# A change to a kernel

A Trainium2 kernel in raw Bass. Each change is traced through the code before it is run; then its result is given, and at the end why.

## The inputs

From the reference program:

~~~python
kernel_name = 'mk_seq_postln_d1_jaxref_r8_af30f6'
~~~

The reference program's inputs, by name, type and shape:

~~~text
L0_attn_x: float32 [2, 512, 256]
L0_attn_W_qkvz: float32 [256, 12288]
L0_attn_W_ba: float32 [256, 64]
L0_attn_conv_w: float32 [8192, 4]
L0_attn_dt_bias: float32 [32]
L0_attn_A_log: float32 [32]
L0_attn_norm_w: float32 [128]
L0_attn_W_out: float32 [4096, 256]
L0_ffn_Wr: float32 [256, 12]
L0_ffn_br: float32 [12]
L0_ffn_w1: float32 [12, 256, 640]
L0_ffn_b1: float32 [12, 640]
L0_ffn_w2: float32 [12, 640, 256]
L0_ffn_b2: float32 [12, 256]
L0_ffn_Wp1: float32 [256, 128]
L0_ffn_bp1: float32 [128]
L0_ffn_Wp2: float32 [128, 1]
L0_ffn_bp2: float32 [1]
~~~

## The kernel

This version passes the check below. Parts that the changes do not touch are left out, as marked.

~~~python
from contextlib import ExitStack
from dataclasses import dataclass
from typing import Callable
import concourse.bass as bass
from concourse import mybir
from concourse.alu_op_type import AluOpType as ALU
F32 = mybir.dt.float32
F16 = mybir.dt.float16
BF16 = mybir.dt.bfloat16
I32 = mybir.dt.int32
U32 = mybir.dt.uint32
ACT = mybir.ActivationFunctionType
AX = mybir.AxisListType.X
P = 128
B, S, H = 2, 512, 256
NK, NV, D = 16, 32, 128
R = NV // NK
HT = H // P
# ... lines 19 to 27 left out
E, TOPK, I = 12, 3, 640
IT = I // P
HP = H // 2
# ... lines 31 to 273 left out
def attention(nc, ins, y_tok, const, ones, ident16, zero, bank, sb, sem, experts):
    Z0 = sb("Z0", [P, U, P], F16)
    res0 = sb("res0", [P, 4, 4, P], F16)
    res1 = sb("res1", [P, 4, 4, P], BF16)
    once = sb("once", [P, 2, 4, P], F16)
    aL = sb("aL", [P, U, P], F16)
    aH = sb("aH", [P, U, P], F16)
    X0 = sb("X0", [P, U, P], F16)
    aT = sb("aT", [P, 2, 4, P])
    con = sb("con", [P, 2, B * S])
    w_qkv = sb("w_qkv", [P, HT, 4 * P])
    qkv16 = sb("qkv16", [P, 2, HT, 4 * P], F16)
    gl = sb("gl", [P, 2, 2, 4, P], F16)
    sq = sb("sq", [P, B * S])
    Y = sb("Y", [P, 2, U // 2, P // 2], F16)
    ymask = sb("ymask", [P, LEVELS, P // 2])
    unit_cols = sb("unit_cols", [P, LEVELS, P // 2], F16)
    minus16 = sb("minus16", [P, P], F16)
    lower16 = sb("lower16", [P, P], F16)
# ... lines 293 to 309 left out
    x16 = sb("x16", [P, 2, HT, B * S], F16)
    z16 = sb("z16", [P, 2, HT, R * P], F16)
    w_z = sb("w_z", [P, HT, R * P])
    zs = sb("zs", [P, U, P])
    oo = sb("oo", [P, U, P])
    oo16 = sb("oo16", [P, 4, 2, 4, P], F16)
    out16 = sb("out16", [P, 2, R, H], F16)
    w_out = sb("w_out", [P, R, H])
# ... lines 318 to 327 left out
    oT = sqo[:].rearrange("p s b r d -> p s (b r d)").bitcast(F16).rearrange("p s (k u d) -> p s k u d", k=2, u=4)
    w_ba = rh[:].rearrange("p b r d -> p (b r d)")[:, 0:HT * 2 * NV].rearrange("p (a n) -> p a n", a=HT)
    logg_half = once[:].rearrange("p g u t -> p (g u t)")
    xT = Z[:].rearrange("p u t -> p (u t)").rearrange("p (a t) -> p a t", a=HT)
# ... lines 332 to 383 left out
    def half16(x):
        return x.bitcast(F16).rearrange("p (u t) -> p u t", u=8)
# ... lines 386 to 395 left out
    def sync(sp):
# ... lines 397 to 400 left out
        def load(n, par, which):
            if which == "qkv":
# ... lines 403 to 408 left out
            elif which == "z":
# ... lines 410 to 416 left out
        def load_rest(n, par, which):
            if n or which != "qkv":
                load(n, par, which)
# ... lines 420 to 460 left out
    def tensor(pe):
        mm, turn = nc.tensor.matmul, nc.tensor.transpose
# ... lines 463 to 469 left out
        def gate_rows(b):
            for m in range(b * CH, (b + 1) * CH):
                for a in range(HT):
                    last = mm(bank[:, GATE_BANKS[0], m * 64:(m + 1) * 64], xT[:, a, m * P:(m + 1) * P], w_ba[:, a, :],
                              start=(a == 0), stop=(a == HT - 1))
# ... lines 475 to 489 left out
        def proj(n, par, t):
# ... lines 491 to 495 left out
            for b in range(B):
                if n == i == 0:
                    pe.wait_ge(x16_low, b + 1)
                for a in range(HT):
                    for k, (w, x) in enumerate(PARTS):
                        last = mm(bank[:, b], qkv16[:, w, a, t * P:(t + 1) * P], x16[:, x, a, b * S:(b + 1) * S],
                                  start=(a == k == 0), stop=(a == HT - 1 and k == len(PARTS) - 1))
# ... lines 503 to 547 left out
        def start(n, par, g):
            pe.wait_ge(aH_ready, 4 * n + g + 1)
            out = take(n, "st", g)
            for j in range(4):
                at = slice(j * P, (j + 1) * P)
                last = mm(out[:, at], aH[:, 4 * g + j], ident16[:], start=True, stop=True)
            filled(last, "st", g)
        def turn_start(n, par, h):
            is_free(pe, n, ("st", 2 * h), ("st", 2 * h + 1), taking=("x0", h))
            out = half16(take(n, "x0", h))
            for j in range(8):
                last = turn(out[:, j], X0[:, 8 * h + j], ident16[:])
# ... lines 560 to 587 left out
        def residual(n, par, g):
# ... lines 589 to 591 left out
            for j in range(4):
# ... lines 593 to 595 left out
                last = mm(out[:, at], minus16[:], ident16[:], start=False, stop=True)
# ... lines 597 to 604 left out
        def finish_z(n, par, g):
            is_free(pe, n, ("res", g), ("once", g), taking=("Z", g))
            out = take(n, "Z", g)
            for j in range(4):
# ... lines 609 to 612 left out
                last = mm(out[:, at], ident16[:], Z0[:, u], start=False, stop=True)
            filled(last, "Z", g)
        def z(n, par, i):
# ... lines 616 to 618 left out
            for j in range(2):
                m = 2 * i + j
                for a in range(HT):
                    for k, (x, w) in enumerate(PARTS):
                        last = mm(out[:, j * 256:(j + 1) * 256], x16[:, x, a, m * P:(m + 1) * P], z16[:, w, a, :],
                                  start=(a == k == 0), stop=(a == HT - 1 and k == len(PARTS) - 1))
# ... lines 625 to 664 left out
        def output(n, par, g):
# ... lines 666 to 669 left out
            for j in range(2):
                for r in range(R):
                    for i, (o, w) in enumerate(PARTS):
                        last = mm(out[:, j * H:(j + 1) * H], oT[:, g % 2, o, 2 * j + r], out16[:, w, r, :],
# ... lines 674 to 680 left out
    def scalar(act):
# ... lines 682 to 694 left out
        def gate_powers():
            act.wait_ge(gate_step, 13)
            for which in (GAMMA, KAPPA, TOTAL):
                if which == KAPPA:
                    src = kappa_arg
                else:
                    src = bank[:, GATE_BANKS[which == GAMMA], 0:256].rearrange("p (n u) -> p n u", n=NK)
                do(gates[:, :, which].rearrange("p n m r -> p n (m r)"), src, ACT.Exp).then_inc(gate_step, 1)
        high_x(0)
        def split(n, par, which):
            if which == "qkv":
# ... lines 706 to 709 left out
            elif which == "z":
# ... lines 711 to 856 left out
    def vector(dve):
# ... lines 858 to 863 left out
        def second_half():
            low_x(1)
            dve.wait_ge(const_in, 16)
            nc.vector.tensor_copy(ident16[:], ident)
# ... lines 868 to 912 left out
        def split(n, par, which):
            if which == "qkv":
# ... lines 915 to 917 left out
            elif which == "z":
# ... lines 919 to 936 left out
        def gate_copy(n, par, _):
# ... lines 938 to 1045 left out
            is_full(dve, n, ("op", g))
            dst = acc[:, 2 * g:2 * g + 2].rearrange("p m h -> p (m h)")
            freed(stt(out=dst, in0=at_bank("op", g), scalar=1.0 / SCALE, in1=dst, op0=ALU.mult, op1=ALU.add),
                  "op", g)
            if n == NK - 1:
                is_free(dve, n, ("op", g))
                experts.normalise(dve, g)
        run(dve, {"split": split, "tap": tap, "gc": gate_copy, "norm": norm, "tok": tok, "kk": products,
                  "aT": factor, "st": start, "y": y_level, "p": p_level, "res": residual, "ks": ks, "su": su,
                  "pdl": pdl, "sum": sum_squares, "weigh": weigh, "op": output},
            then={("split", "qkv"): second_half, ("tap", 1): gate_terms, ("tok", 1): gate_args})
    def gpsimd(pool):
        tt = nc.gpsimd.tensor_tensor
        nc.gpsimd.memset(zero[:], 0.0).then_inc(cleared, 1)
        nc.gpsimd.memset(floor[:], P * EPS)
        nc.gpsimd.memset(half[:], -0.5).then_inc(rso_ready, 1)
        pool.wait_ge(rso_ready, 1)
        pool.wait_ge(const_in, 16)
        def norm(n, par, t):
            pool.wait_ge(ss_ready, n + 1)
            is_free(pool, n, ("tok", 0, 1), ("tok", 1, 1))
            tt(rs[:], ss[:], floor[:], ALU.add).then_inc(rs_sum, 1)
            pool.wait_ge(rs_sum, n + 1)
            tt(rs[:], rs[:], half[:, 0:M], ALU.pow).then_inc(rs_ready, 1)
        def decay_operand(n, par, g):
            pool.wait_ge(gc_ready, n + 1)
            is_full(pool, n, ("decay", g - 2) if g >= 2 else ("decay", g + 2, 1))
            for k, which in enumerate((LOGG_HIGH, LOGG_LOW)):
                last = tt(gl[:, g % 2, k].rearrange("p (m r) d -> p m r d", m=2),
                          upper.unsqueeze(1).unsqueeze(1).broadcast_to([P, 2, R, P]),
                          gc[:, par, which, 2 * g:2 * g + 2].unsqueeze(3).broadcast_to([P, 2, R, P]), ALU.mult)
            last.then_inc(gl_ready, 1)
        def weights(n, par, g):
            is_free(pool, n, ("decay", g), ("kk", g))
            is_full(pool, n, ("pdl", 2 * (g % 2) + 1, 2))
            tt(pT[:, par, 4 * g:4 * g + 4].rearrange("p (m r) d -> p m r d", m=2),
               kkm[:, g % 2, :, 1].unsqueeze(2).broadcast_to([P, 2, R, P]), decay[:, g % 2], ALU.mult)\
                .then_inc(p_ready, 1)
        def unit_part(n, par, g):
            pool.wait_ge(aT_ready, 4 * n + g + 1)
            nc.gpsimd.affine_select(out=aT[:, g % 2], in_=aT[:, g % 2], pattern=[[0, 4], [1, P]], base=0,
                                    channel_multiplier=-1, compare_op=ALU.not_equal, fill=1.0)\
                .then_inc(unit_ready, 1)
        def low_part(n, par, g):
            pool.wait_ge(aH_ready, 4 * n + g + 1)
            tt(aL[:, 4 * g:4 * g + 4], aT[:, g % 2], aH[:, 4 * g:4 * g + 4], ALU.subtract).then_inc(aL_ready, 1)
        def decayed_keys(n, par, c):
            if c == 0:
                pool.wait_ge(gc_ready, n + 1)
            is_free(pool, n, ("tok", 1))
            is_full(pool, n, ("su", c - 2) if c >= 2 else ("su", 2 - c, 1))
            tt(kd[:, c % 2],
               k_tok[:, par].rearrange("p (b c) d -> p b c d", b=B)[:, :, c].unsqueeze(2)
               .broadcast_to([P, B, R, P]),
               gc[:, par, KAPPA].rearrange("p (b c) r -> p b c r", b=B)[:, :, c].unsqueeze(3)
               .broadcast_to([P, B, R, P]), ALU.mult).then_inc(kd_ready, 1)
        def low_outputs(n, par, g):
            pool.wait_ge(oo_high, 4 * n + g + 1)
            tt(oo16[:, g, 1], oo[:, 4 * g:4 * g + 4], oo16[:, g, 0], ALU.subtract).then_inc(oo_low, 1)
        def power(n, par, _):
            pool.wait_ge(sum_done, 5 * n + 5)
            if after(n, 1):
                pool.wait_ge(gated, 4 * n)
            tt(rso[:], sso[:], half[:], ALU.pow).then_inc(rso_ready, 1)
        run(pool, {"sq1": norm, "gl": decay_operand, "pT": weights, "unit": unit_part, "aL": low_part, "kd": decayed_keys,
                   "low": low_outputs, "power": power})
    return sync, tensor, scalar, vector, gpsimd
SPARSE = (TOPK * B * S + E * (P - 1)) // P
DYN = SPARSE - E
W = HT * I
IOTA, TOKEN = slice(0, P), slice(P, P + M)
ROW, SPARE = slice(P + M, P + M + 1), slice(P + M + 1, P + M + 2)
BOUND = slice(P + M + 2, P + 2 * M + 1)
FIRST_SLOT, EXTRA_SLOT = slice(P + 2 * M + 1, P + 2 * M + 1 + E), slice(P + 2 * M + 1 + E, P + 2 * M + 1 + 2 * E)
INDEX = P + 2 * M + 1 + 2 * E
GB, XB, OB = 4, 8, 4
HIGHS, LOWS = (2, 1, 1, 2, 1, 2, 1, 2, 2), (2, 2, 1, 2, 1, 2, 2, 1, 2, 2, 1)
PARTS_A, PARTS_B = range(0, 2), range(2, IT)
LOGIT_BANK, POS_BANK, COUNT_BANK, ID_BANK = 3, 5, 4, 6
TURN_BANKS = (0, 1)
H_BANKS = ((0, 1), (2, 3))
WIDE_BANKS = (0, 3)
O_BANKS = (6, 7)
GATE_BANK, BIAS_BANKS, ROW_BANK = 5, (4, 5), 4
POOL_BANKS = ((0, 1), (2, 3))
HIDDEN_BANK, PHI_BANK = 4, 5
@dataclass
class Experts:
    load_early: Callable
    load_next: Callable
    load: Callable
    load_late: Callable
    high: Callable
    low: Callable
    normalise: Callable
    sync: Callable
    tensor: Callable
    scalar: Callable
    vector: Callable
    gpsimd: Callable
    zeroed: object
    clear_rows: list
def feed_forward(nc, ins, y, const, ones, ident16, bank, out_dram, sb, sem):
    wts = sb("wts", [P, E, 2, 2, W], F16)
    spare_w = sb("spare_w", [P, 2 * W])
    iota16 = sb("iota16", [P, P], F16)
    stats = sb("stats", [P, M, 6])
    mv = sb("mv", [P, M, 2])
    rstd = sb("rstd", [P, M])
    power = sb("power", [P, M])
    means = sb("means", [P, CH])
    index = sb("index", [P, INDEX])
    b1p = sb("b1p", [P, E, IT])
    wr = sb("wr", [P, HT, E])
    br = sb("br", [P, E])
    before = sb("before", [P, E, E])
    b1e = sb("b1e", [E, I])
    b2 = sb("b2", [E, H])
    b2_16 = sb("b2_16", [E, 2, H], F16)
    wp2 = sb("wp2", [P, 1])
    bp1 = sb("bp1", [P, 1])
    bp2 = sb("bp2", [P, 1])
    strict16 = sb("strict16", [P, P], F16)
    ones16 = sb("ones16", [P, P], F16)
    b1s = sb("b1s", [P, E, IT])
    b1d = sb("b1d", [P, IT, DYN])
    top = sb("top", [P, M])
    rtop = sb("rtop", [P, M])
    tile_f = sb("tile_f", [P, DYN])
    tile_i = sb("tile_i", [P, DYN], I32)
    gsh = sb("gsh", [P, SPARSE])
    sums = sb("sums", [P, 2, E])
    share = sb("share", [P, E])
    extra = sb("extra", [P, E])
    first_of = sb("first_of", [P, E])
    gidx = sb("gidx", [P, SPARSE], I32)
    sidx = sb("sidx", [P, SPARSE], I32)
    pooled = sb("pooled", [P, HT, B])
    pr1 = sb("pr1", [P, B])
    phi = sb("phi", [P, B])
    y_room = sb("y_room", [P, 2 * W])
    room = sb("room", [P, 2 * W])
    hot = sb("hot", [P, 4 * I])
    xg = sb("xg", [P, GB, 2 * H], F16)
    xT = sb("xT", [P, XB, 2 * HT, P], F16)
    osb = sb("osb", [P, OB, H])
    logit = sb("logit", [P, M, E])
    prob = sb("prob", [P, M, E])
    best = sb("best", [P, M, 8])
    bestx = sb("bestx", [P, M, 8], U32)
    ew = sb("ew", [P, M, TOPK])
    pick = sb("pick", [P, TOPK, M, E])
    prod = sb("prod", [P, TOPK, M, E])
    weigh = sb("weigh", [P, M, E])
    sel16 = sb("sel16", [P, M, E], F16)
    slot_f = sb("slot_f", [P, TOPK, M])
    slot_i = sb("slot_i", [P, 3, TOPK, M], I32)
    low_k = sb("low_k", [P, TOPK, M])
    tile_k = sb("tile_k", [P, TOPK, M])
    hi_tile = sb("hi_tile", [E, DYN])
    gate16 = sb("gate16", [P, 2, M, E], F16)
    gT16 = sb("gT16", [E, 2, B * S], F16)
    y16 = y_room[:, 0:M * H].bitcast(F16).rearrange("p (m c) -> p m c", m=M)
    wp1 = spare_w[:, B * S:B * S + HT * HP].rearrange("p (a e) -> p a e", a=HT)
    wp2w = spare_w[:, B * S + HT * HP:B * S + HT * HP + P]
    rows2 = wts[:].rearrange("p e w k i -> p e w (k i)")
    yT = room[:, 0:HT * B * S].rearrange("p (a t) -> p a t", a=HT)
    facc = room[:, 0:M * H].rearrange("p (m h) -> p m h", m=M)
    facc2 = xT[:].rearrange("p k a t -> p (k a t)").bitcast(F32)[:, 0:M * H].rearrange("p (m h) -> p m h", m=M)
    gated_b2 = y_room[:, 0:M * H].rearrange("p (m h) -> p m h", m=M)
    h32 = hot[:, 0:2 * I].rearrange("p (k i) -> p k i", k=2)
    h16 = hot[:, 2 * I:4 * I].bitcast(F16).rearrange("p (k w i) -> p k w i", k=2, w=2)
    low_hot = hot[:, 0:TOPK * M * P // 2].bitcast(F16).rearrange("p (k t) -> p k t", t=P)
    hi_hot = hot[:, TOPK * M * P // 2:TOPK * M * (P + SPARSE + 1) // 2].bitcast(F16)\
        .rearrange("p (k t) -> p k t", t=SPARSE + 1)[:, :, 0:SPARSE]
    ident, strict = const[:, 0], const[:, 1]
    y_dram = nc.dram_tensor("y_rows", (B * S, 2 * H), F16, kind="Internal").ap()
    sums_dram = [nc.dram_tensor(f"sum_rows{i}", (B * S + P, H), F32, kind="Internal").ap() for i in range(2)]
    clear_rows = [d.rearrange("(p k) (c h) -> p (k c) h", p=P, h=P)[:, k:k + 6] for d in sums_dram for k in range(0, 2 * (M + 1), 6)]
    zeroed = sem("zeroed")
    w_in = [sem(f"w_in{e}") for e in range(E)]
    wr_in, par_in, wp1_in, stored = map(sem, ("wr_in", "par_in", "wp1_in", "stored"))
    w_high, w_low = sem("w_high"), sem("w_low")
    norm_step, rstd_ready, y_ready, yT_full, yT_evac, y16_high, y16_low, y16_out = map(sem, (
        "norm_step", "rstd_ready", "y_ready", "yT_full", "yT_evac", "y16_high", "y16_low", "y16_out"))
    route, logits_full, chosen, placed, hot_low, hot_high, ids_full, slots = map(sem, (
# ... lines 1232 to 1247 left out
    def raw(e):
        if e >= E - 3:
            return (spare_w, y_room, room)[e - E + 3][:]
        return wts[:, e + 3].rearrange("p w k i -> p (w k i)").bitcast(F32)
# ... lines 1252 to 1263 left out
        at = slice(ms.start, ms.stop)
# ... lines 1265 to 1295 left out
    def part(e, w, low):
        if w:
            return wts[:, e, 1].rearrange("p w k -> p (w k)").rearrange("p (t w h) -> p t w h", t=IT, w=2)[:, :, low]
        return wts[:, e, 0, low].rearrange("p (t h) -> p t h", t=IT)
    def raw_part(e, w):
        return raw(e)[:, w * W:(w + 1) * W].rearrange("p (t h) -> p t h", t=IT)
    def high(act, e, w):
        act.wait_ge(w_in[e], 16)
        if e >= 3:
            low_done(act, e - 3, w)
# ... lines 1306 to 1310 left out
    def low_done(eng, e, w):
        eng.wait_ge(w_low, 2 * e + w + 1)
    def normalise(dve, g):
# ... lines 1314 to 1316 left out
        if g == M // 2 - 1:
            norm_apply(dve, g, rows_of(g), y_ready)
            for k in range(4):
                dve.wait_ge(y16_high, k + 1)
                nc.vector.tensor_tensor(y16[:, 2 * k:2 * k + 2, H:2 * H], y[:, 2 * k:2 * k + 2],
                                        y16[:, 2 * k:2 * k + 2, 0:H], ALU.subtract).then_inc(y16_low, 1)
    def sync(sp):
# ... lines 1324 to 1333 left out
        for j in range(SPARSE):
# ... lines 1335 to 1338 left out
            if j == E + 3:
                low_done(sp, E - 3, 1)
# ... lines 1341 to 1345 left out
                sp.dma_start(to[:, 2 * g:2 * g + 2], d[2 * g * P:(2 * g + 2) * P].rearrange("(m p) h -> p m h", p=P))\
                    .then_inc(back[g], 16)
        for m in range(M):
            if m < CH:
                sp.wait_ge(first_mixed, m + 1)
            else:
                sp.wait_ge(mixed, m - CH + 1)
            sp.dma_start(out_dram.rearrange("b (m p) h -> (b m) p h", p=P)[m], y[:, m]).then_inc(stored, 16)
        sp.wait_ge(stored, 16 * M)
    def tensor(pe):
        mm, turn = nc.tensor.matmul, nc.tensor.transpose
        def turn_rows(g):
            pe.wait_ge(y_ready, 2 * g + 2)
            if g >= 2:
                pe.wait_ge(yT_evac, g - 1)
            for j, m in enumerate(rows_of(g)):
                for a in range(HT):
                    last = turn(bank[:, TURN_BANKS[g % 2], (a * 2 + j) * P:(a * 2 + j + 1) * P],
                                y[:, m, a * P:(a + 1) * P], ident)
            last.then_inc(yT_full, 1)
        def logits(g):
            pe.wait_ge(yT_evac, g + 1)
            for m in rows_of(g):
                for a in range(HT):
                    last = mm(bank[:, LOGIT_BANK, m * E:(m + 1) * E], yT[:, a, m * P:(m + 1) * P], wr[:, a, :],
                              start=(a == 0), stop=(a == HT - 1))
            last.then_inc(logits_full, 1)
        def places():
            pe.wait_ge(chosen, 1)
            pe.wait_ge(consts_made, 3)
            for m in range(M):
                last = mm(bank[:, COUNT_BANK, 0:E], ones16[:], sel16[:, m], start=(m == 0), stop=(m == M - 1))
            last.then_inc(placed, 1)
            mine = sel16[:].rearrange("p m e -> p (m e)")
            mm(bank[:, POS_BANK, 0:M * E], strict16[:], mine, start=True, stop=False)
            for d in range(1, M):
                last = mm(bank[:, POS_BANK, d * E:M * E], ones16[:], mine[:, 0:(M - d) * E], start=False, stop=(d == M - 1))
            last.then_inc(placed, 1)
        def tokens():
            for k in range(TOPK):
                if k == 0:
                    pe.wait_ge(hot_high, 2)
                pe.wait_ge(hot_low, k + 1)
                for m in range(M):
                    at = k * M + m
                    last = mm(bank[:, ID_BANK, 0:SPARSE], low_hot[:, at], hi_hot[:, at],
                              start=(at == 0), stop=(at == TOPK * M - 1))
            last.then_inc(ids_full, 1)
        def gate_sums():
            pe.wait_ge(weighed, 1)
            mm(bank[:, COUNT_BANK, 2 * P:2 * P + M * E], ones[:], weigh[:].rearrange("p m e -> p (m e)"),
               start=True, stop=True).then_inc(shares_full, 1)
        def turn_gates(i):
            pe.wait_ge(gate_parts, 2)
            if i:
                pe.wait_ge(gT_evac, 1)
            for m in range(M):
                last = turn(bank[0:E, GATE_BANK].bitcast(F16)[:, m * P:(m + 1) * P], gate16[:, i, m, :], ident16[:])
            last.then_inc(gT_full, 1)
        def spread_biases():
            pe.wait_ge(tile_known, 2)
            pe.wait_ge(par_in, 96)
            pe.wait_ge(shares_full, 1)
            for t in range(IT):
                last = mm(bank[:, ROW_BANK, t * DYN:(t + 1) * DYN], b1e[:, t * P:(t + 1) * P], hi_tile[:], start=True, stop=True)
            last.then_inc(b1_full, 1)
        def biases(k):
            pe.wait_ge(gT_evac, 2)
            pe.wait_ge(b2_parts, 2)
            if k == 0:
                pe.wait_ge(b1_ready, 1)
            if k >= 2:
                pe.wait_ge(b_evac, k - 1)
            for j in range(2):
                m = 2 * k + j
                for i, (w, g) in enumerate(PARTS):
                    last = mm(bank[:, BIAS_BANKS[k % 2], j * H:(j + 1) * H], gT16[:, g, m * P:(m + 1) * P], b2_16[:, w],
                              start=(i == 0), stop=(i == len(PARTS) - 1))
            last.then_inc(b_full, 1)
        expert = {}
        def weights(j, which, w, at):
            if j < E:
                return wts[:, j, which, w, at]
            return wts[:, bass.ds(expert[j], 1), which, w, at].rearrange("p e i -> p (e i)")
        def both_rows(j, at):
            return rows2[:, bass.ds(expert[j], 1), 1, at].rearrange("p e i -> p (e i)")
        def first(j):
            if j < E:
                low_done(pe, j, 0)
            if j == E:
                pe.wait_ge(tile_known, 1)
                pe.wait_ge(b1_ready, 1)
            if j == E + 1:
                pe.wait_ge(b_evac, 4)
            if j >= E:
                expert[j] = pe.value_load(tile_i[0:1, j - E:j - E + 1], min_val=0, max_val=E - 1)
            pe.wait_ge(turned[j % XB], 16 * (j // XB) + 16)
            if j == E:
                pe.wait_ge(h_evac, 2 * E)
            x = xT[:, j % XB].rearrange("p (x a) t -> p a x t", x=2)
            for half, ts in enumerate((PARTS_A, PARTS_B)):
                if j >= 2:
                    pe.wait_ge(h_evac if j < E + 2 else h_sum, 2 * (j - 2) + half + 1 - (0 if j < E + 2 else 2 * E))
                for i, t in enumerate(ts):
                    for a in range(HT):
                        at = slice(a * I + t * P, a * I + (t + 1) * P)
                        if j < E:
                            for k, (w, part) in enumerate(PARTS):
                                last = mm(bank[:, H_BANKS[j % 2][half], i * P:(i + 1) * P], weights(j, 0, w, at), x[:, a, part],
                                          start=(a == k == 0), stop=(a == HT - 1 and k == len(PARTS) - 1))
                            continue
                        both = bank[:, WIDE_BANKS[j % 2] + t // 2, 2 * P * (t % 2):2 * P * (t % 2 + 1)]
                        mm(both, weights(j, 0, 0, at), x[:, a], start=(a == 0), stop=False)
                        last = mm(both[:, 0:P], weights(j, 0, 1, at), x[:, a, 0], start=False, stop=(a == HT - 1))
                last.then_inc(h_full, 1)
        def second(j):
            if j < E:
                low_done(pe, j, 1)
            if j >= 2:
                pe.wait_ge(o_evac, j - 1)
            out = bank[:, O_BANKS[j % 2]]
            for t in range(IT):
                if t in (0, PARTS_B[0]):
                    pe.wait_ge(h_low, 2 * j + (1 if t == 0 else 2))
                at = slice(2 * t * H, 2 * (t + 1) * H)
                hi, lo = (h16[:, j % 2, k, t * P:(t + 1) * P] for k in range(2))
                if j < E:
                    mm(out[:, 0:H], hi, rows2[:, j, 1, at.start:at.start + H], start=(t == 0), stop=False)
                    mm(out[:, 0:H], hi, rows2[:, j, 1, at.start + H:at.stop], start=False, stop=False)
                    last = mm(out[:, 0:H], lo, rows2[:, j, 1, at.start:at.start + H], start=False, stop=(t == IT - 1))
                    continue
                mm(out, hi, both_rows(j, at), start=(t == 0), stop=False)
                last = mm(out[:, 0:H], lo, both_rows(j, slice(at.start, at.start + H)), start=False, stop=(t == IT - 1))
            last.then_inc(o_full, 1)
        def pool_rows(k):
            b, half = divmod(k, 2)
            pe.wait_ge(joined, k + 1)
            for a in range(HT):
                for c in range(2 * half, 2 * half + 2):
                    last = mm(bank[:, POOL_BANKS[b][a], 0:1], facc[:, b * CH + c, a * P:(a + 1) * P],
                              ones[:, 0:1], start=(c == 0), stop=(c == CH - 1))
            if half:
                last.then_inc(pool_full, 1)
        def pool_hidden(b):
            pe.wait_ge(pool_made, b + 1)
            pe.wait_ge(wp1_in, 16)
            for a in range(HT):
                last = mm(bank[:, HIDDEN_BANK, b:b + 1], wp1[:, a], pooled[:, a, b:b + 1],
                          start=(a == 0), stop=(a == HT - 1))
            last.then_inc(hidden_full, 1)
        def pool_phi(b):
            pe.wait_ge(hidden_made, b + 1)
            mm(bank[:, PHI_BANK, b:b + 1], wp2w, pr1[:, b:b + 1], start=True, stop=True).then_inc(phi_full, 1)
        turn_rows(0)
        pe.wait_ge(wr_in, 64)
        turn_rows(1)
        logits(0)
        turn_rows(2)
        logits(1)
        turn_rows(3)
        logits(2)
        logits(3)
        places()
        tokens()
        gate_sums()
        first(0)
        extras = {5: spread_biases, 6: lambda: turn_gates(0), 7: lambda: turn_gates(1),
                  **{8 + k: (lambda k=k: biases(k)) for k in range(4)}}
        for j in range(1, SPARSE):
            first(j)
            second(j - 1)
            if j in extras:
                extras[j]()
        second(SPARSE - 1)
        for b in range(B):
            pool_rows(2 * b)
            pool_rows(2 * b + 1)
            pool_hidden(b)
            pool_phi(b)
    def scalar(act):
        do = nc.scalar.activation
        do(top[:, 0:1], ones[:, 0:1], ACT.Exp)
        for g in range(4):
            act.wait_ge(yT_full, g + 1)
            src = bank[:, TURN_BANKS[g % 2]].rearrange("p (a t) -> p a t", a=HT)
            do(yT[:, :, 2 * g * P:(2 * g + 2) * P], src, ACT.Copy).then_inc(yT_evac, 1)
            do(y16[:, 2 * g:2 * g + 2, 0:H], y[:, 2 * g:2 * g + 2], ACT.Copy).then_inc(y16_high, 1)
        high(act, 2, 0)
        act.wait_ge(chance, 2)
        do(prob[:], prob[:], ACT.Exp).then_inc(chance, 1)
        do(ew[:], ew[:], ACT.Exp).then_inc(chance, 1)
        high(act, 2, 1)
        act.wait_ge(hot_high, 1)
        for m in range(M):
            at = hi_hot.rearrange("p (k m) t -> p k m t", k=TOPK)[:, :, m]
            last = do(at, at, ACT.Copy, scale=index[:, TOKEN][:, m:m + 1])
        last.then_inc(hot_high, 1)
        act.wait_ge(par_in, 96)
        do(b2_16[:, 0], b2[:], ACT.Copy, scale=SCALE).then_inc(b2_parts, 1)
        act.wait_ge(weight, 1)
        do(ew[:], best[:, :, 0:TOPK], ACT.Exp).then_inc(weight, 1)
        for e in (3, 4):
            high(act, e, 0)
            high(act, e, 1)
        def hidden(j):
            for half, ts in enumerate((PARTS_A, PARTS_B)):
                act.wait_ge(h_full, 2 * j + half + 1)
                if j == 0 and half == 0:
                    act.wait_ge(ids_full, 1)
                    act.wait_ge(share_made, 2)
                if j >= 2:
                    act.wait_ge(h_low, 2 * (j - 2) + half + 1)
                if j == E:
                    act.wait_ge(b1_ready, 1)
                    act.wait_ge(share_made, 3)
                for i, t in enumerate(ts):
                    if j < E:
                        src, kind, bias = bank[:, H_BANKS[j % 2][half], i * P:(i + 1) * P], ACT.Relu, b1s[:, j, t:t + 1]
                    else:
                        src = bank[:, WIDE_BANKS[j % 2] + t // 2, 2 * P * (t % 2):2 * P * (t % 2) + P]
                        kind, bias = ACT.Identity, b1d[:, t, j - E:j - E + 1]
                    last = do(h32[:, j % 2, t * P:(t + 1) * P], src, kind, bias=bias, scale=gsh[:, j:j + 1])
                last.then_inc(h_evac, 1)
        def rows_out(j):
            act.wait_ge(o_full, j + 1)
            if j >= OB:
                act.wait_ge(added[j % 2], 16 * ((j - OB) // 2 + 1))
            do(osb[:, j % OB], bank[:, O_BANKS[j % 2], 0:H], ACT.Copy).then_inc(o_evac, 1)
        def bias_rows(k):
            act.wait_ge(b_full, k + 1)
            low_done(act, E - 2, 1)
            do(gated_b2[:, 2 * k:2 * k + 2].rearrange("p m h -> p (m h)"), bank[:, BIAS_BANKS[k % 2]],
               ACT.Copy, scale=1.0 / SCALE).then_inc(b_evac, 1)
        def gate_rows(i):
            act.wait_ge(gT_full, i + 1)
            do(gT16[:, i], bank[0:E, GATE_BANK].bitcast(F16), ACT.Copy).then_inc(gT_evac, 1)
        weights = iter([(e, w) for e in range(5, E) for w in range(2)])
        for j in range(SPARSE):
            hidden(j)
            if 1 <= j <= E:
                rows_out(j - 1)
            if j in (6, 7):
                gate_rows(j - 6)
            if 9 <= j < 12:
                bias_rows(j - 9)
            if j == 11:
                bias_rows(3)
            for _ in range(HIGHS[j] if j < len(HIGHS) else 0):
# ... lines 1594 to 1607 left out
    def vector(dve):
# ... lines 1609 to 1691 left out
        tt(b1s[:], b1p[:], share[:].unsqueeze(2).broadcast_to([P, E, IT]), ALU.mult).then_inc(share_made, 1)
# ... lines 1693 to 1721 left out
        def biases_in():
            dve.wait_ge(b1_full, 1)
            ts(b1d[:].rearrange("p t j -> p (t j)"), bank[:, ROW_BANK, 0:IT * DYN], SCALE, None, ALU.mult).then_inc(b1_ready, 1)
        def hidden(j):
            for half, (c, d) in enumerate(((0, 2 * P), (2 * P, I))):
# ... lines 1727 to 1737 left out
            for half, (c, d) in enumerate(((0, 2 * P), (2 * P, I))):
# ... lines 1739 to 1742 left out
            for half, (c, d) in enumerate(((0, 2 * P), (2 * P, I))):
# ... lines 1744 to 1761 left out
        for j in range(SPARSE):
# ... lines 1763 to 1765 left out
            for _ in range(LOWS[j] if j < len(LOWS) else 0):
# ... lines 1767 to 1770 left out
        low_done(dve, E - 3, 1)
# ... lines 1772 to 1779 left out
        def pool_mean(b):
            dve.wait_ge(pool_full, b + 1)
            for a in range(HT):
# ... lines 1783 to 1819 left out
    def gpsimd(pool):
        nc.gpsimd.memset(power[:], -0.5).then_inc(power_made, 1)
        pool.wait_ge(power_made, 1)
        by_row = bass.IndirectOffsetOnAxis
# ... lines 1824 to 1851 left out
def program(nc, ins, out):
    with ExitStack() as ctx:
        y = ctx.enter_context(nc.sbuf_tensor("y", [P, M, H], F32))
        const = ctx.enter_context(nc.sbuf_tensor("const_sb", [P, 5, P], F32))
        ones = ctx.enter_context(nc.sbuf_tensor("ones", [P, P], F32))
        ident16 = ctx.enter_context(nc.sbuf_tensor("ident16", [P, P], F16))
        zero = ctx.enter_context(nc.sbuf_tensor("zero", [P, P], F32))
        bank = ctx.enter_context(nc.psum_tensor("bank", [P, 8, 512], F32))
        def sem(name):
            return ctx.enter_context(nc.semaphore(name))
        def buffers(stack):
            return lambda name, shape, dtype=F32: stack.enter_context(nc.sbuf_tensor(name, shape, dtype))
        with ExitStack() as stack:
            experts = feed_forward(nc, ins, y, const, ones, ident16, bank, out, buffers(stack), sem)
        with ExitStack() as stack:
            sync, tensor, scalar, vector, gpsimd = attention(nc, ins, y, const, ones, ident16, zero, bank, buffers(stack), sem, experts)
            with nc.Block() as block:
                @block.sync
                def _(sp):
# ... lines 1871 to 1873 left out
                def _(pe):
# ... lines 1875 to 1877 left out
                def _(act):
# ... lines 1879 to 1881 left out
                def _(dve):
# ... lines 1883 to 1885 left out
                def _(pool):
                    gpsimd(pool)
                    experts.gpsimd(pool)
def constants():
    import numpy as np
    i, j = np.indices((P, P))
    const = np.stack([i == j, i < j, i <= j, i > j, (i == j) - ((i % 2 == 1) & (j == i - 1)).astype(np.float32)], 1)
# ... lines 1893 to 1907 left out
def kernel(**inputs):
# ... lines 1909 to 1918 left out
    arrays = {
        "x": x, "xT": np.ascontiguousarray(x.reshape(B * S, H).T),
        "taps": np.ascontiguousarray(np.concatenate(tiles, 1).transpose(0, 2, 1, 3)),
        "b1p": np.ascontiguousarray(ffn("b1").reshape(E, IT, P).transpose(2, 0, 1)),
        "w": np.ascontiguousarray(np.concatenate([
            ffn("w1").reshape(E, HT, P, I).transpose(0, 2, 1, 3).reshape(E, P, HT * I),
            ffn("w2").reshape(E, IT, P, H).transpose(0, 2, 1, 3).reshape(E, P, IT * H)], 2)),
# ... lines 1926 to 1933 left out
    out = nc.dram_tensor("out_dram", (B, S, H), F32, kind="ExternalOutput").ap()
# ... lines 1935 to 1937 left out
~~~

## The check

Each version is built for the chip and then run in the instruction-level simulator with its race detector on. The run must end, and the outputs must be finite and agree with the reference within bounds. A version can fail by a data race, a semaphore race, a deadlock, NaN or inf, wrong values, a read of memory that it has not written, or a refusal by the build. The simulator fills memory that was never written with NaN and refuses most reads of bytes that still belong to an earlier tile.

## Change 1, to the kernel above

~~~diff
--- before.py
+++ after.py
@@ -1145,7 +1145,17 @@
     gpsimd: Callable
     zeroed: object
     clear_rows: list
+def shifted_weights(nc):
+    views = {}
+    for at in [w * W + a * I + t * P for w in range(2) for a in range(HT) for t in range(IT)]\
+            + [2 * W + 2 * t * H for t in range(IT)]:
+        with ExitStack() as stack:
+            if at:
+                stack.enter_context(nc.sbuf_tensor(f"wts_skip{at}", [P, at], F16))
+            views[at] = stack.enter_context(nc.sbuf_tensor(f"wts_from{at}", [P, E, 4 * W], F16))
+    return views
 def feed_forward(nc, ins, y, const, ones, ident16, bank, out_dram, sb, sem):
+    wts_from = shifted_weights(nc)
     wts = sb("wts", [P, E, 2, 2, W], F16)
     spare_w = sb("spare_w", [P, 2 * W])
     iota16 = sb("iota16", [P, P], F16)
@@ -1426,9 +1436,11 @@
         def weights(j, which, w, at):
             if j < E:
                 return wts[:, j, which, w, at]
-            return wts[:, bass.ds(expert[j], 1), which, w, at].rearrange("p e i -> p (e i)")
+            return held(j, which * 2 * W + w * W + at.start, P)
+        def held(j, at, n):
+            return wts_from[at][:, bass.ds(expert[j], 1), 0:n].rearrange("p e i -> p (e i)")
         def both_rows(j, at):
-            return rows2[:, bass.ds(expert[j], 1), 1, at].rearrange("p e i -> p (e i)")
+            return held(j, 2 * W + at.start, at.stop - at.start)
         def first(j):
             if j < E:
                 low_done(pe, j, 0)
~~~

### Trace

1. The hunks, in order.
- Hunk 1 adds `shifted_weights(nc)`. For each offset `at` it opens an `ExitStack`, allocates `wts_skip{at}` of shape `[P, at]` F16 when `at` is nonzero, then `wts_from{at}` of shape `[P, E, 4 * W]` F16, and closes the stack. `feed_forward` calls it on the line before `wts = sb("wts", [P, E, 2, 2, W], F16)`.
- Hunk 2 makes `weights` for `j >= E` and `both_rows` return `held(...)`, which reads `wts_from[at][:, bass.ds(expert[j], 1), 0:n]` in place of `wts` and `rows2`. The users are TensorE matmuls into `WIDE_BANKS` and `O_BANKS`. No semaphore or wait is added or removed.

2. Constants. H = 256 and P = 128 give HT = 2. I = 640 gives IT = 5 and W = HT·I = 1280. SPARSE = (3·1024 + 12·127) // 128 = 4596 // 128 = 35, so DYN = 23 and the changed path runs for j = 12 to 34. One expert occupies 4·W = 5120 F16 elements, 10240 bytes. Both `wts` and every `wts_from` hold 12·5120 elements, 122880 bytes per partition.

3. The keys built. First list: w·1280 + a·640 + t·128, which gives 0, 128, ..., 512, 640, ..., 1152, then 1280, ..., 2432: twenty values. Second list: 2560 + 512·t, which gives 2560, 3072, 3584, 4096, 4608. All 25 values differ, so all tensor names are unique.

4. Is every key that is asked for present? In `first(j)`, `at = slice(a * I + t * P, ...)` and the calls are `weights(j, 0, 0, at)` and `weights(j, 0, 1, at)`. The key is 0 + w·1280 + a·640 + t·128, which is the first list. The width P equals the old slice width. In `second(j)`, `at = slice(2 * t * H, 2 * (t + 1) * H)`, so `both_rows(j, at)` asks for key 2560 + 512·t with n = 512. `both_rows(j, slice(at.start, at.start + H))` asks for the same key with n = 256. Every lookup hits the second list.

5. Does the index arithmetic reproduce the old elements, if the views lie `at` elements past the start of `wts`? Old `wts[:, e, 0, w, at]` is element e·5120 + w·1280 + at.start of the row. New: base offset `at` plus e·5120 plus 0 to 127, the same number. Old `rows2[:, e, 1, at]` is e·5120 + 2560 + at.start, and the new key 2560 + at.start matches. First trip, j = 12, t = 0, a = 0, w = 0: `wts_from0`, offset e·5120. Middle, j = 23, t = 2, a = 1, w = 1: key 1280 + 640 + 256 = 2176. Last, j = 34, t = 4 of `second`: key 4608, n = 512, and for e = 11 the end is 56320 + 4608 + 512 = 61440, exactly the end of `wts`. The addressed elements stay inside the bytes of `wts`.

6. Bounds within the view: `0:n` with n at most 512 lies within 5120, and `value_load(..., min_val=0, max_val=E - 1)` bounds the expert index to 0 to 11 on a dimension of 12. No access leaves its own tensor. Shapes after `rearrange("p e i -> p (e i)")` are [128, 128], [128, 512] and [128, 256], all F16 in SBUF, starting at even byte addresses: legal TensorE operands.

7. Space. Before `feed_forward`, `program` holds `y` (M = 8, as `M * P` rows cover 1024 tokens: 8192 bytes), `const` 2560, `ones` 512, `ident16` 256 and `zero` 512, together 12032 bytes. The largest temporary pair is 4608·2 + 122880 = 132096 bytes, and each pair is released before the next. The peak of 144128 bytes is far below the roughly 208 KiB usable that the Trainium skill gives in "SBUF — State Buffer". The build has room.

8. Do the views overlap `wts`? Each pair is allocated from the same free point and released, and `wts` is the next allocation. The passing code relies on reuse after release: the `feed_forward` stack closes before `attention` allocates its buffers. Each skip is a multiple of 256 bytes, so padding is unlikely to move a view. The overlap is therefore plausible; if it failed, the views would point at other bytes, which leads to the same finding as below.

9. Who writes the bytes under the name `wts_from{at}` before the first read? The printed uses of the new tensors are the allocation and `held`, which is only a matmul input. The writers go through the name `wts`: `raw(e)` returns `wts[:, e + 3]...bitcast(F32)` for the load, and `part(e, w, low)` returns views of `wts[:, e, 1]` and `wts[:, e, 0, low]`. The bodies of `high` and `low` are left out, but the diff does not touch them, so they cannot name `wts_from`. No instruction ever writes a `wts_from` tensor.

10. Follow that to the first read. Trips j = 0 to 11 of `first` use `wts[:, j, which, w, at]` and are unchanged. At j = 12, `first(12)` passes its waits, loads `expert[12]`, and issues `mm(both, weights(j, 0, 0, at), x[:, a], start=(a == 0), stop=False)` with t = 0, a = 0. Its stationary operand is `wts_from0[:, e, 0:128]`. Those bytes were last written as `wts`, a different tensor. The simulator refuses most reads of bytes that belong to another tile, and these bytes were never written through `wts_from0`. This read falls under that refusal whatever expert index is loaded.

11. Does other reuse in the passing code contradict step 10? The `attention` buffers share addresses with the `feed_forward` buffers, but the printed readers of `wts` come after writes under the name `wts`, ordered by `low_done`. Inside `feed_forward`, the aliases `rows2`, `y16`, `facc2` and `h16` are rearranged or bitcast views of one handle, not second tensors. The change introduces the case of one name written and another read.

12. Ordering. Is the read racing with the weight writers? `first(j)` for `j < E` runs `low_done(pe, j, 0)`, the last waiting `w_low >= 23` at j = 11, ahead of `first(12)`, which reads only `which = 0`. `second(11)` runs `low_done(pe, 11, 1)`, `w_low >= 24`, ahead of `second(12)`. These waits are kept, and by address the same bytes are read as before. The PSUM banks, `start` and `stop` flags and the `h_full` and `o_full` increments are unchanged, so no new race or hang arises.

13. Build refusal. The handles are used after their stacks close, as with every `feed_forward` buffer whose stack has ended when the block is traced; the printed lines show that use is required for the kernel to exist at all. A register-offset operand on dimension 1 steps 5120 elements in both forms. The Trainium skill does not say how a builder treats overlapping tensors, and no printed line points to a refusal.

14. Weighing. Keys, offsets, shapes, space and waits all close, and by address the values would equal the old ones. One fault is certain on every schedule: the first matmul of `first(12)` reads `wts_from0`, which nothing wrote under that name and whose bytes belong to `wts`. A build refusal would come earlier but has no support in the printed lines. The forecast is a refused read of memory holding another tensor's data.

Verdict before the run: it reads memory that it has not written, or goes out of bounds (chance of passing: 17 in 100).

### Result

The version read memory that it had not written, or went out of bounds.

~~~text
RuntimeError: Attempt to read data for sbuf tensor wts_from0 (id: 11) accessed memory that's potentially conflicting with
  - wts (line 1875, 
~~~

## Why change 1 failed

Another version passed the same check. Against the failing version:

~~~diff
--- before.py
+++ after.py
@@ -1126,6 +1126,7 @@
 H_BANKS = ((0, 1), (2, 3))
 WIDE_BANKS = (0, 3)
 O_BANKS = (6, 7)
+SPARE_BANK = 7
 GATE_BANK, BIAS_BANKS, ROW_BANK = 5, (4, 5), 4
 POOL_BANKS = ((0, 1), (2, 3))
 HIDDEN_BANK, PHI_BANK = 4, 5
@@ -1145,17 +1146,7 @@
     gpsimd: Callable
     zeroed: object
     clear_rows: list
-def shifted_weights(nc):
-    views = {}
-    for at in [w * W + a * I + t * P for w in range(2) for a in range(HT) for t in range(IT)]\
-            + [2 * W + 2 * t * H for t in range(IT)]:
-        with ExitStack() as stack:
-            if at:
-                stack.enter_context(nc.sbuf_tensor(f"wts_skip{at}", [P, at], F16))
-            views[at] = stack.enter_context(nc.sbuf_tensor(f"wts_from{at}", [P, E, 4 * W], F16))
-    return views
 def feed_forward(nc, ins, y, const, ones, ident16, bank, out_dram, sb, sem):
-    wts_from = shifted_weights(nc)
     wts = sb("wts", [P, E, 2, 2, W], F16)
     spare_w = sb("spare_w", [P, 2 * W])
     iota16 = sb("iota16", [P, P], F16)
@@ -1436,11 +1427,9 @@
         def weights(j, which, w, at):
             if j < E:
                 return wts[:, j, which, w, at]
-            return held(j, which * 2 * W + w * W + at.start, P)
-        def held(j, at, n):
-            return wts_from[at][:, bass.ds(expert[j], 1), 0:n].rearrange("p e i -> p (e i)")
+            return wts[:, bass.ds(expert[j], 1), which, w, at].rearrange("p e i -> p (e i)")
         def both_rows(j, at):
-            return held(j, 2 * W + at.start, at.stop - at.start)
+            return rows2[:, bass.ds(expert[j], 1), 1, at].rearrange("p e i -> p (e i)")
         def first(j):
             if j < E:
                 low_done(pe, j, 0)
@@ -1508,6 +1497,10 @@
         def pool_phi(b):
             pe.wait_ge(hidden_made, b + 1)
             mm(bank[:, PHI_BANK, b:b + 1], wp2w, pr1[:, b:b + 1], start=True, stop=True).then_inc(phi_full, 1)
+        def stay_busy(n):
+            low_done(pe, 0, 1)
+            for _ in range(n):
+                mm(bank[:, SPARE_BANK], ident16[:], rows2[:, 0, 0, 0:512], start=True, stop=True)
         turn_rows(0)
         pe.wait_ge(wr_in, 64)
         turn_rows(1)
@@ -1517,9 +1510,12 @@
         turn_rows(3)
         logits(2)
         logits(3)
+        stay_busy(8)
         places()
+        stay_busy(18)
         tokens()
         gate_sums()
+        stay_busy(12)
         first(0)
         extras = {5: spread_biases, 6: lambda: turn_gates(0), 7: lambda: turn_gates(1),
                   **{8 + k: (lambda k=k: biases(k)) for k in range(4)}}
~~~

The message names the pair: a read of `wts_from0` touched memory in conflict with `wts`. `shifted_weights` allocates `wts_from0` with no skip tensor and releases it, and `wts = sb("wts", ...)` is allocated once the other 24 pairs have also been released, over bytes that overlap it, as the message reports. The loads and splits fill those bytes through views of `wts` (`raw`, `part`); `wts_from` appears only in `held`, as a matmul input. Trips j = 0 to 11 read `wts` itself. At j = 12, t = 0, a = 0, `mm(both, weights(j, 0, 0, at), x[:, a], start=(a == 0), stop=False)` computes key 0 and reads `wts_from0`.

The deciding rule is the check's own, confirmed by the message: most reads through one tensor of bytes that belong to another, this matmul's among them, are refused, whatever waits order them.

The passing version deletes `shifted_weights` and `held` and reads `wts[:, bass.ds(expert[j], 1), which, w, at]` and `rows2[...]` again. That cures the fault by withdrawing the alias: writer and reader share one handle. The `SPARE_BANK` and `stay_busy` lines that it also adds play no part in the cure.

On a chip (not run) likely only the checker objects: `low_done(pe, j, 0)` and `low_done(pe, j, 1)` still order the writes, and key 0 plus e·5120 addresses the old elements if both tensors start at the same address. The message shows overlap; exact placement of the 24 shifted views is not shown.

The trace in hindsight. Steps 9 and 10 decided it: no writer under the name `wts_from`, and the first read at j = 12 through `wts_from0`, the tensor the message names. Step 7 inferred M = 8 from left-out lines; step 8 guessed the placement; step 9 argued about the unprinted bodies of `high` and `low`; step 11 assumed how `attention` buffers reuse addresses. The result settles step 13's doubt, since the build accepted the overlapping tensors, and step 8's doubt for `wts_from0`, which does overlap `wts`. The exact offsets of the other 24 views remain not run.

To carry over. When a change reads SBUF through a newly allocated tensor placed over another tensor's bytes, list who writes under the new name before its first read. For most reads, correct offsets and waits do not satisfy the simulator if the writes all go through the other name.
